# A change to a kernel

A Trainium2 kernel in raw Bass. Each change is traced through the code before it is run; then its result is given, and at the end why.

## The inputs

The reference program's inputs, by name, type and shape:

~~~text
x: float32 [32, 64, 128]
ctx_512: float32 [32, 64, 64]
itok_BxS2xS_0_7: int32 [32, 64, 64]
L0_attn_W_dkv: float32 [128, 32]
L0_attn_W_uk: float32 [32, 512]
L0_attn_W_uv: float32 [32, 512]
L0_attn_W_dq: float32 [128, 64]
L0_attn_W_uq: float32 [64, 512]
L0_attn_W_qr: float32 [64, 256]
L0_attn_W_kr: float32 [128, 32]
L0_attn_W_out: float32 [512, 128]
L0_attn_idx_wq: float32 [128, 256]
L0_attn_idx_wk: float32 [128, 64]
L0_attn_idx_w: float32 [4]
L0_attn_raw_delta: float32 [16]
L0_xattn_proj_in: float32 [8, 256, 128]
L0_xattn_proj_out: float32 [8, 128, 256]
L0_ffn_router_w: float32 [8, 128]
L0_ffn_router_b: float32 [8]
L0_ffn_w1: float32 [8, 1024, 128]
L0_ffn_b1: float32 [8, 1024]
L0_ffn_w2: float32 [8, 128, 512]
L0_ffn_b2: float32 [8, 128]
L1_attn_in_proj_w: float32 [512, 128]
L1_attn_conv_w: float32 [256, 4]
L1_attn_conv_b: float32 [256]
L1_attn_x_proj_w: float32 [40, 256]
L1_attn_dt_proj_w: float32 [256, 8]
L1_attn_dt_proj_b: float32 [256]
L1_attn_A_log: float32 [256, 16]
L1_attn_D: float32 [256]
L1_attn_conv_wb: float32 [256, 4]
L1_attn_conv_bb: float32 [256]
L1_attn_x_proj_wb: float32 [40, 256]
L1_attn_dt_proj_wb: float32 [256, 8]
L1_attn_dt_proj_bb: float32 [256]
L1_attn_A_b_log: float32 [256, 16]
L1_attn_D_b: float32 [256]
L1_attn_out_proj_w: float32 [128, 256]
L1_xattn_ln1_g: float32 [128]
L1_xattn_ln1_b: float32 [128]
L1_xattn_ln2_g: float32 [128]
L1_xattn_ln2_b: float32 [128]
L1_xattn_a1_wq: float32 [16, 128, 32]
L1_xattn_a1_wk: float32 [16, 128, 32]
L1_xattn_a1_wv: float32 [16, 128, 32]
L1_xattn_a1_li1_w: float32 [512, 128]
L1_xattn_a1_li1_b: float32 [128]
L1_xattn_a1_lnx_g: float32 [128]
L1_xattn_a1_lnx_b: float32 [128]
L1_xattn_a1_lny_g: float32 [128]
L1_xattn_a1_lny_b: float32 [128]
L1_xattn_a1_ln3_g: float32 [128]
L1_xattn_a1_ln3_b: float32 [128]
L1_xattn_a1_li2_w: float32 [128, 512]
L1_xattn_a1_li2_b: float32 [512]
L1_xattn_a1_li3_w: float32 [512, 128]
L1_xattn_a1_li3_b: float32 [128]
L1_xattn_a2_wq: float32 [16, 128, 32]
L1_xattn_a2_wk: float32 [16, 64, 32]
L1_xattn_a2_wv: float32 [16, 64, 32]
L1_xattn_a2_li1_w: float32 [512, 128]
L1_xattn_a2_li1_b: float32 [128]
L1_xattn_a2_lnx_g: float32 [128]
L1_xattn_a2_lnx_b: float32 [128]
L1_xattn_a2_lny_g: float32 [64]
L1_xattn_a2_lny_b: float32 [64]
L1_xattn_a2_ln3_g: float32 [128]
L1_xattn_a2_ln3_b: float32 [128]
L1_xattn_a2_li2_w: float32 [128, 512]
L1_xattn_a2_li2_b: float32 [512]
L1_xattn_a2_li3_w: float32 [512, 128]
L1_xattn_a2_li3_b: float32 [128]
L1_ffn_g_info: float32 [12, 2, 128]
L1_ffn_W_qkv: float32 [128, 384]
L1_ffn_W_proj: float32 [128, 128]
L1_ffn_b_proj: float32 [128]
~~~

## The kernel

This version passes the check below. Parts that the changes do not touch are left out, as marked.

~~~python
from contextlib import ExitStack, contextmanager
import numpy as np
import concourse.bass as bass
from concourse import mybir
F32 = mybir.dt.float32
BF16 = mybir.dt.bfloat16
I32 = mybir.dt.int32
ALU = mybir.AluOpType
ACT = mybir.ActivationFunctionType
AX = mybir.AxisListType.X
P = 128
SEQ = 64
NSEQ = 32
TOK = SEQ * NSEQ
CH = 512
NCH = TOK // CH
BCH = CH // SEQ
PAIR = 2 * SEQ
NPAIR = CH // PAIR
BIG = float(2.0 ** 100)
EXPERTS = 8
STATE = 16
REG = 5
def rope_tables():
    half = 16
# ... lines 26 to 133 left out
def pack(parts):
    where, at = {}, 0
# ... lines 136 to 139 left out
    whole = np.zeros((P, at), np.float32)
    for name, a in parts.items():
        rows, c, shape = where[name]
        whole[:rows, c:c + int(np.prod(shape))] = a.reshape(rows, -1)
    return whole, where
class Core:
    def __init__(self, nc, ctx):
        self.nc, self.ctx, self.sems, self.w = nc, ctx, [], {}
    def keep(self, name, shape, dt=F32):
        return self.ctx.enter_context(self.nc.sbuf_tensor(name, shape, dt))
    def sem(self, name):
        s = self.stage_ctx.enter_context(self.nc.semaphore(name))
        self.sems.append(s)
        return s
# ... lines 154 to 163 left out
class Count:
    def __init__(self, eng, sem):
        self.eng, self.sem, self.n = eng, sem, 0
    def __call__(self, ins):
        self.n += 1
        ins.then_inc(self.sem, 1)
        self.eng.wait_ge(self.sem, self.n)
def groups(ap, k=SEQ):
    return ap.rearrange("p (g k) -> p g k", k=k)
def spread(ap, n):
    return ap.unsqueeze(2).to_broadcast([ap.shape[0], ap.shape[1], n])
def layer_norm(k, tag, outs, src=None, total=None, rows=P, halves=2):
# ... lines 176 to 178 left out
    summed, centered, squared, meaned, rooted, chain = (k.sem(f"{tag}_{s}") for s in (
        "summed", "centered", "squared", "meaned", "rooted", "chain"))
    with ExitStack() as ctx:
# ... lines 182 to 186 left out
        cut = lambda t, h: t[0:rows, h * n:(h + 1) * n]
# ... lines 188 to 190 left out
        def _(pe):
            for h in range(halves):
                if total:
                    pe.wait_ge(summed, h + 1)
                nc.tensor.matmul(cps(h), center[0:rows], cut(z, h), start=True, stop=True).then_inc(centered, 1)
            for h in range(halves):
                pe.wait_ge(squared, h + 1)
                nc.tensor.matmul(vps(h), mean[0:rows], cut(sq, h), start=True, stop=True).then_inc(meaned, 1)
        @block.scalar
        def _(act):
            for h in range(halves):
                act.wait_ge(centered, h + 1)
                nc.scalar.activation(cut(sq, h), cps(h), ACT.Square).then_inc(squared, 1)
            for h in range(halves):
                act.wait_ge(meaned, h + 1)
                nc.scalar.activation(cut(rstd, h), vps(h), ACT.Ln, bias=w["eps"][0:rows]).then_inc(rooted, 1)
                act.wait_ge(rooted, 2 * h + 1)
                nc.scalar.activation(cut(rstd, h), cut(rstd, h), ACT.Exp, scale=-0.5).then_inc(rooted, 1)
        @block.vector
        def _(dve):
            link = Count(dve, chain)
            for h in range(halves if total else 0):
                parts = total["parts"]
                for i, part in enumerate(parts):
                    dst = cut(z, h)
                    first = cut(total["psum"], h) if i == 0 else dst
                    if i == 0 and total.get("bias") is not None:
                        ins = nc.vector.scalar_tensor_tensor(dst, first, total["bias"], cut(part, h), ALU.add, ALU.add)
                    else:
                        ins = nc.vector.tensor_tensor(dst, first, cut(part, h), ALU.add)
                    if i + 1 < len(parts):
                        link(ins)
                ins.then_inc(summed, 1)
            for h in range(halves):
                dve.wait_ge(rooted, 2 * h + 2)
                for dst, gain, shift in outs:
                    if gain is None:
                        nc.vector.tensor_tensor(cut(dst, h), cps(h), cut(rstd, h), ALU.mult)
                    else:
                        link(nc.vector.scalar_tensor_tensor(cut(tmp, h), cps(h), gain, cut(rstd, h), ALU.mult, ALU.mult))
# ... lines 231 to 393 stand in the diff
    with nc.Block() as block:
        @block.sync
        def _(sp):
            for name, _ in PACKS:
                sp.dma_start(k.packs[name][:, :], aps[name]).then_inc(loaded, 16)
            sp.wait_ge(loaded, 16 * len(PACKS))
    for name, _ in PACKS:
        for part, (rows, at, shape) in where[name].items():
            n = int(np.prod(shape))
            ap = k.packs[name][0:rows, at:at + n]
            if len(shape) == 2:
                ap = ap.rearrange("p (a b) -> p a b", b=shape[1])
            if len(shape) == 3:
                ap = ap.rearrange("p (a b c) -> p a b c", b=shape[1], c=shape[2])
            k.w[part] = ap
def setup(k):
    nc, w = k.nc, k.w
    wq = k.keep("wq0", [64, 8, 96])
    wvo = k.keep("wvo0", [P, 2, P])
    rope = k.keep("rope", [64, SEQ])
    decay = k.keep("decay", [P, 2, 2, STATE])
    guide = k.keep("guide", [P, 2])
    foldb = k.keep("foldb", [96, 32], BF16)
    k.w.update(wq0=wq, wvo0=wvo, rope=rope, decay=decay, guide=guide, foldb=foldb)
    s_pe, s_act, s_dve = k.sem("setup_pe"), k.sem("setup_act"), k.sem("setup_dve")
    with nc.sbuf_tensor("turn", [64, 8], F32) as turn, nc.sbuf_tensor("unit", [P, 4], F32) as unit, \
            nc.sbuf_tensor("ropet", [64, SEQ], F32) as ropet, nc.Block() as block:
# ... lines 421 to 428 left out
            ins.then_inc(s_pe, 1)
            pe.wait_ge(s_act, 1)
            nc.tensor.matmul(k.ps[2][:, 0:1], w["heads8"], unit[:, 0:1], start=True, stop=True).then_inc(s_pe, 1)
        @block.scalar
        def _(act):
            link = Count(act, s_act)
            link(nc.scalar.activation(unit[:, 0:1], w["qg"], ACT.Square))
            act.wait_ge(s_pe, 2)
            link(nc.scalar.activation(unit[:, 1:2], k.ps[2][:, 0:1], ACT.Ln))
            link(nc.scalar.activation(unit[:, 2:3], unit[:, 1:2], ACT.Exp, scale=-0.5))
            for d in range(2):
                link(nc.scalar.activation(decay[:, d], w[f"alog{d}"], ACT.Exp))
            link(nc.scalar.activation(turn[:, 0:1], w["delta"], ACT.Exp, scale=-1.0))
            nc.scalar.activation(wq[:, :, 64:96], k.ps[0][0:64, 0:256].rearrange("p (h c) -> p h c", h=8), ACT.Copy)
            link(nc.scalar.activation(wvo[:, :, :], k.ps[1][:, 0:256].rearrange("p (t c) -> p t c", t=2), ACT.Copy))
            act.wait_ge(s_dve, 3)
            link(nc.scalar.activation(turn[:, 4:5], turn[:, 3:4], ACT.Sin))
            link(nc.scalar.activation(turn[:, 5:6], turn[:, 2:3], ACT.Sin, scale=3.141592))
        @block.vector
        def _(dve):
            link = Count(dve, s_dve)
            dve.wait_ge(s_act, 6)
# ... lines 451 to 457 stand in the diff
            link(nc.vector.tensor_copy(wq[:, :, 0:64], w["qr4"]))
            dve.wait_ge(s_act, 9)
            link(nc.vector.tensor_tensor(turn[:, 6:7], turn[:, 5:6], turn[:, 5:6], ALU.mult))
            link(nc.vector.tensor_scalar(turn[:, 7:8], turn[:, 6:7], -2.0, 1.0, ALU.mult, ALU.add))
            link(nc.vector.tensor_scalar(ropet[:, :], w["ropeU"], turn[:, 7:8], None, ALU.mult))
            link(nc.vector.scalar_tensor_tensor(rope[:, :], w["ropeW"], turn[:, 4:5], ropet[:, :], ALU.mult, ALU.add))
def attn0(k):
    nc, w, X = k.nc, k.w, k.X
    with ExitStack() as ctx:
        sb = lambda n, s: ctx.enter_context(nc.sbuf_tensor(f"a0_{n}", s, F32))
        lat, Q, K, V, O = sb("lat", [64, CH]), sb("q", [96, 4, BCH, 2, SEQ]), sb("k", [96, CH]), sb("v", [P, NPAIR, 32]), sb("o", [P, 2, CH])
        with nc.sbuf_tensor("a0_soft", [64, 2, CH], F32) as soft, nc.sbuf_tensor("a0_kr", [64, CH], F32) as kr:
            raw, latd, bounded, logd, turned, vdone, folded = (k.sem(f"a0_{s}") for s in (
                "raw", "latd", "bounded", "logd", "turned", "vdone", "folded"))
            chain, achain = k.sem("a0_chain"), k.sem("a0_achain")
            table = w["rope"][:, :].unsqueeze(1).to_broadcast([64, BCH, SEQ])
            bank = lambda i: k.ps[i % 4]
            with nc.Block() as block:
                @block.tensor
                def _(pe):
                    nc.tensor.matmul(k.ps[4][0:64, :], w["wdq"], X[:, :], start=True, stop=True).then_inc(latd, 1)
                    nc.tensor.matmul(bank(0)[0:96, :], w["wkv"], X[:, :], start=True, stop=True).then_inc(raw, 1)
                    for p in range(NPAIR):
                        ins = nc.tensor.matmul(k.ps[5][:, 32 * p:32 * p + 32], X[:, p * PAIR:(p + 1) * PAIR], w["wkv"][:, 64:96],
# ... lines 482 to 484 left out
                    for h in range(8):
                        if h >= 3:
                            pe.wait_ge(turned, h - 2)
                        nc.tensor.matmul(bank(h + 1)[0:96, :], w["wq0"][:, h, :], lat[:, :], start=True, stop=True).then_inc(raw, 1)
                    pe.wait_ge(turned, 1)
                    nc.tensor.matmul(k.ps[6][0:64, :], w["fold64"], kr[:, :], start=True, stop=True).then_inc(folded, 1)
                @block.scalar
                def _(act):
                    act.wait_ge(latd, 1)
                    nc.scalar.activation(lat[:, :], k.ps[4][0:64, :], ACT.Copy).then_inc(latd, 1)
                    link = Count(act, achain)
                    for i in range(9):
                        dst = groups(K[64:96, :]) if i == 0 else Q[64:96, (i - 1) // 2, :, (i - 1) % 2, :]
# ... lines 498 to 500 left out
                        nc.scalar.activation(soft[:, i % 2, :], soft[:, i % 2, :], ACT.Ln, bias=1.0).then_inc(logd, 1)
# ... lines 502 to 506 left out
                def _(dve):
                    link = Count(dve, chain)
                    def bound(i):
                        dve.wait_ge(raw, i + 1)
                        nc.vector.tensor_scalar(soft[:, i % 2, :], bank(i)[0:64, :], 40.0, None, ALU.min).then_inc(bounded, 1)
                    bound(0)
                    for i in range(9):
# ... lines 514 to 517 left out
                        dst = groups(kr[:, :]) if i == 0 else Q[0:64, (i - 1) // 2, :, (i - 1) % 2, :]
                        ins = nc.vector.tensor_tensor(dst, groups(soft[:, i % 2, :]), table, ALU.mult)
                        ins.then_inc(turned, 1)
                        dve.wait_ge(turned, i + 1)
        attention(k, "a0a", Q, K, V, float(96 ** -0.5), True, O)
        done = k.sem("a0_out")
# ... lines 524 to 529 left out
def moe(k):
    nc, w, X = k.nc, k.w, k.X
    sent, picked, gated, gates_sb, hidden, scaled = (k.sem(f"moe_{s}") for s in (
        "sent", "picked", "gated", "gates_sb", "hidden", "scaled"))
    NT = 2 * EXPERTS
    with ExitStack() as ctx:
        sb = lambda n, s, dt=F32: ctx.enter_context(nc.sbuf_tensor(f"moe_{n}", s, dt))
# ... lines 537 to 546 left out
        def _(pe):
            def hide(i):
                if i >= 4:
                    pe.wait_ge(scaled, i - 3)
                nc.tensor.matmul(k.ps[i % 4][:, :], w["pin"][:, i * P:(i + 1) * P], X[:, :], start=True, stop=True).then_inc(hidden, 1)
            hide(0)
            hide(1)
            for e in range(EXPERTS):
# ... lines 555 to 557 left out
                for s in range(2):
                    rows = slice(64 * s, 64 * s + 64)
# ... lines 560 to 569 left out
        def _(act):
            for e in range(EXPERTS):
                act.wait_ge(gated, e + 1)
                b = 4 + 2 * (e % 2)
                dst = gate[:, e, :].rearrange("p (n s q) -> p s n q", s=2, q=SEQ)
# ... lines 575 to 578 left out
        def _(dve):
            dve.wait_ge(sent, 32)
            for e in range(EXPERTS):
                nc.vector.scalar_tensor_tensor(mine[:, e, :], pick[:, :], float(e), weight[:, :], ALU.is_equal,
                                               ALU.mult).then_inc(picked, 1)
            for i in range(NT):
                dve.wait_ge(hidden, i + 1)
                dve.wait_ge(gates_sb, i // 2 + 1)
                nc.vector.scalar_tensor_tensor(H[:, i % 4, :], k.ps[i % 4][:, :], 0.0, gate[:, i // 2, :], ALU.max,
                                               ALU.mult).then_inc(scaled, 1)
    layer_norm(k, "moen", [(X, None, None)], total={"z": k.Z, "psum": k.ps[7], "parts": [X]})
def ffn(k):
    nc, w, X = k.nc, k.w, k.X
    T = CH // P
    with ExitStack() as ctx:
        sb = lambda n, s, dt=F32: ctx.enter_context(nc.sbuf_tensor(f"ffn_{n}", s, dt))
        L, hot, eq, hot2 = (sb(n, [P, T, EXPERTS]) for n in ("l", "hot", "eq", "hot2"))
        best, second, pr, ex = (sb(n, [P, T]) for n in ("best", "second", "pr", "ex"))
        G = sb("g", [P, EXPERTS, T])
        gate, S, H, O, acc = (sb("gate", [P, EXPERTS, CH]), sb("s", [P, 2, CH]), sb("h", [P, 2, 4, CH]), sb("o", [P, 2, CH]),
                              sb("acc", [P, CH]))
        logits, chain, raised, chosen, gated, gates_sb = (k.sem(f"ffn_{s}") for s in (
            "logits", "chain", "raised", "chosen", "gated", "gates_sb"))
        with nc.Block() as block:
# ... lines 603 to 616 left out
            def _(act):
                act.wait_ge(chain, 13)
                nc.scalar.activation(ex[:, :], ex[:, :], ACT.Exp).then_inc(raised, 1)
                for e in range(EXPERTS):
                    act.wait_ge(gated, e + 1)
                    nc.scalar.activation(gate[:, e, :], k.ps[1 + e % 2][:, :], ACT.Copy).then_inc(gates_sb, 1)
            @block.vector
            def _(dve):
# ... lines 625 to 646 left out
                tt(G[:, :, :].rearrange("p e t -> p t e"), hot[:, :, :], hot2[:, :, :], ALU.add).then_inc(chosen, 1)
        up, silud, hidden, down, weighed, summed = (k.sem(f"ffn_{s}") for s in (
            "up", "silud", "hidden", "down", "weighed", "summed"))
        with nc.Block() as block:
            @block.tensor
            def _(pe):
# ... lines 653 to 659 left out
                for e in range(EXPERTS):
                    for f in range(4):
# ... lines 662 to 664 left out
                        for half in range(2):
                            at = e * 1024 + (4 * half + f) * P
# ... lines 667 to 681 left out
            def _(dve):
                def weigh(e):
                    dve.wait_ge(down, e + 1)
                    if e >= 2:
                        dve.wait_ge(summed, e - 1)
                    nc.vector.scalar_tensor_tensor(O[:, e % 2, :], k.ps[4 + e % 2][:, :], w["b2"][:, e:e + 1], gate[:, e, :],
                                                   ALU.add, ALU.mult).then_inc(weighed, 1)
                for e in range(EXPERTS):
                    if e >= 2:
                        dve.wait_ge(down, e - 1)
                    for f in range(4):
                        i = 4 * e + f
                        dve.wait_ge(silud, i + 1)
                        nc.vector.scalar_tensor_tensor(H[:, e % 2, f, :], k.ps[2 + i % 2][:, :], w["b1"][:, e, 4 + f:5 + f],
                                                       S[:, i % 2, :], ALU.add, ALU.mult).then_inc(hidden, 1)
# ... lines 697 to 700 left out
            def _(pool):
                for e in range(EXPERTS):
# ... lines 703 to 705 left out
                    else:
                        pool.wait_ge(summed, e)
                        nc.gpsimd.tensor_tensor(acc[:, :], acc[:, :], O[:, e % 2, :], ALU.add).then_inc(summed, 1)
        layer_norm(k, "ffnn", [(X, None, None)], total={"z": k.Z, "psum": acc, "parts": [X]})
def mamba(k):
    nc, w, X = k.nc, k.w, k.X
    with ExitStack() as ctx:
        sb = lambda n, s, dt=F32: ctx.enter_context(nc.sbuf_tensor(f"mb_{n}", s, dt))
        U, ZS = sb("u", [P, 2, 2, CH]), sb("zs", [P, 2, 2, CH])
        back = lambda ap: groups(ap)[:, :, ::-1]
        turned, cleared, inx, inz, padded, convd, chain, actd = (k.sem(f"mb_{s}") for s in (
            "turned", "cleared", "inx", "inz", "padded", "convd", "chain", "actd"))
        with nc.sbuf_tensor("mb_xr", [P, CH], F32) as XR, nc.sbuf_tensor("mb_pad", [P, 4, BCH, SEQ + 3], F32) as pad, \
                nc.sbuf_tensor("mb_conv", [P, 2, CH], F32) as conv, nc.Block() as block:
            @block.tensor
            def _(pe):
                for i in range(4):
                    d, t = divmod(i, 2)
                    if i == 2:
                        pe.wait_ge(turned, 1)
                    src = XR if d else X
                    nc.tensor.matmul(k.ps[i][:, :], w["inT"][:, t * P:(t + 1) * P], src[:, :], start=True, stop=True).then_inc(inx, 1)
# ... lines 728 to 733 left out
            def _(act):
                for i in range(4):
                    act.wait_ge(inx, i + 1)
                    nc.scalar.activation(pad[:, i, :, 3:], groups(k.ps[i][:, :]), ACT.Copy).then_inc(padded, 1)
                for i in range(4):
                    d, t = divmod(i, 2)
                    act.wait_ge(inz, i + 1)
                    nc.scalar.activation(ZS[:, d, t, :], k.ps[4 + i][:, :], ACT.Silu)
                for i in range(4):
                    d, t = divmod(i, 2)
                    act.wait_ge(convd, i + 1)
                    nc.scalar.activation(U[:, d, t, :], conv[:, i % 2, :], ACT.Silu, bias=w[f"convb{d}"][:, t:t + 1]).then_inc(actd, 1)
                nc.scalar.preload_act_table_set("natural_log_exp_and_others")
            @block.vector
            def _(dve):
                link = Count(dve, chain)
                nc.vector.tensor_copy(groups(XR[:, :]), back(X[:, :])).then_inc(turned, 1)
                dve.wait_ge(cleared, 1)
                for i in range(4):
                    d, t = divmod(i, 2)
                    dve.wait_ge(padded, i + 1)
                    if i >= 2:
                        dve.wait_ge(actd, i - 1)
                    cw, dst = w[f"convw{d}"], groups(conv[:, i % 2, :])
                    link(nc.vector.tensor_scalar(dst, pad[:, i, :, 0:SEQ], cw[:, t, 0:1], None, ALU.mult))
                    for j in range(1, 4):
                        ins = nc.vector.scalar_tensor_tensor(dst, pad[:, i, :, j:j + SEQ], cw[:, t, j:j + 1], dst, ALU.mult, ALU.add)
                        if j < 3:
                            link(ins)
# ... lines 763 to 769 stand in the diff
            def _(pe):
                for d in range(2):
                    for t in range(2):
                        ins = nc.tensor.matmul(k.ps[d][0:104, :], w[f"xproj{d}"][:, t, :], U[:, d, t, :], start=t == 0, stop=t == 1)
                    ins.then_inc(xproj, 1)
                for d in range(2):
                    pe.wait_ge(cut, d + 1)
                    for t in range(2):
                        nc.tensor.matmul(k.ps[2 + 2 * d + t][:, :], w[f"dtw{d}"][96:104, t * P:(t + 1) * P], low[96:104, d, :],
                                         start=True, stop=True, tile_position=(96, 0)).then_inc(rates, 1)
            @block.scalar
            def _(act):
                for d in range(2):
                    act.wait_ge(xproj, d + 1)
                    nc.scalar.activation(low[96:104, d, :], k.ps[d][96:104, :], ACT.Copy).then_inc(cut, 1)
                link = Count(act, achain)
                for i in range(4):
                    d, t = divmod(i, 2)
                    act.wait_ge(rated, i + 1)
                    link(nc.scalar.activation(DT[:, d, t, :], DT[:, d, t, :], ACT.Exp))
                    nc.scalar.activation(DT[:, d, t, :], DT[:, d, t, :], ACT.Ln, bias=1.0).then_inc(soft, 1)
            @block.vector
            def _(dve):
                link = Count(dve, bchain)
                for d in range(2):
                    dve.wait_ge(xproj, d + 1)
                    link(nc.vector.tensor_copy(BC[:, d, :], k.ps[d][0:96, :]))
                    link(nc.vector.tensor_tensor(low[0:96, d, :], k.ps[d][0:96, :], BC[:, d, :], ALU.subtract))
                    nc.vector.tensor_copy(BC[32:64, d, :], low[32:64, d, :])
                    link(nc.vector.tensor_copy(mid[64:96, d, :], low[64:96, d, :]))
                    nc.vector.tensor_tensor(BC[64:96, d, :], low[64:96, d, :], mid[64:96, d, :], ALU.subtract)
                    for t in range(2):
                        i = 2 * d + t
                        dve.wait_ge(rates, i + 1)
                        nc.vector.tensor_scalar(DT[:, d, t, :], k.ps[2 + i][:, :], w[f"dtb{d}"][:, t:t + 1], 40.0, ALU.add,
                                                ALU.min).then_inc(rated, 1)
                for i in range(4):
                    d, t = divmod(i, 2)
# ... lines 808 to 842 stand in the diff
                    d, n = divmod(i, STATE)
                    act.wait_ge(ins_rep, i + 1)
                    if i >= 2:
                        act.wait_ge(fed_in, i - 1)
                    nc.scalar.activation(bR[:, i % 2, :], k.ps[i % 2][:, :], ACT.Copy).then_inc(in_sb, 1)
                    if i >= 2:
                        act.wait_ge(ran, i - 1)
                    for t in range(2):
                        ins = nc.scalar.activation(dA[:, i % 2, t * CH:(t + 1) * CH], DT[:, d, t, :], ACT.Exp,
                                                   scale=w["decay"][:, d, t, n:n + 1])
                    ins.then_inc(decayed, 1)
            @block.gpsimd
            def _(pool):
                for i in range(NI):
                    d, n = divmod(i, STATE)
                    pool.wait_ge(in_sb, i + 1)
                    if i >= 2:
# ... lines 860 to 872 stand in the diff
                    dve.wait_ge(ran, i + 1)
                    dve.wait_ge(outs_rep, i + 1)
                    if i >= 2:
                        dve.wait_ge(added, i - 1)
                    nc.vector.tensor_tensor(hC[:, i % 2, :].rearrange("p (t c) -> p t c", t=2),
                                            st[:, :].rearrange("p (t c) -> p t c", t=2),
                                            k.ps[2 + i % 2][:, :].unsqueeze(1).to_broadcast([P, 2, CH]), ALU.mult).then_inc(read, 1)
        skipped, gatedy, outd, dchain = (k.sem(f"mb_{s}") for s in ("skipped", "gatedy", "outd", "dchain"))
        with nc.Block() as block:
            @block.vector
            def _(dve):
                for i in range(4):
                    d, t = divmod(i, 2)
                    nc.vector.scalar_tensor_tensor(DU[:, d, t, :], U[:, d, t, :], w[f"dskip{d}"][:, t:t + 1], k.ps[4 + i][:, :],
                                                   ALU.mult, ALU.add).then_inc(skipped, 1)
                link = Count(dve, dchain)
                dve.wait_ge(outd, 1)
                link(nc.vector.tensor_tensor(k.Z[:, :], k.ps[0][:, :], X[:, :], ALU.add))
                dve.wait_ge(outd, 2)
                link(nc.vector.tensor_tensor(groups(k.Z[:, :]), groups(k.Z[:, :]), back(k.ps[1][:, :]), ALU.add))
            @block.gpsimd
            def _(pool):
                for i in range(4):
                    d, t = divmod(i, 2)
                    pool.wait_ge(skipped, i + 1)
                    nc.gpsimd.tensor_tensor(DU[:, d, t, :], DU[:, d, t, :], ZS[:, d, t, :], ALU.mult).then_inc(gatedy, 1)
# ... lines 899 to 907 left out
def project(k, tag, jobs):
    nc = k.nc
    done, by_act, by_dve = (k.sem(f"{tag}_{s}") for s in ("done", "by_act", "by_dve"))
    bank = lambda i, dst: k.ps[i % 8][:dst.shape[0], 0:dst.shape[1]]
    with nc.Block() as block:
# ... lines 913 to 921 left out
        def _(act):
            for i in range(0, len(jobs), 2):
                act.wait_ge(done, i + 1)
                nc.scalar.activation(jobs[i][0], bank(i, jobs[i][0]), ACT.Copy).then_inc(by_act, 1)
        @block.vector
        def _(dve):
            for i in range(1, len(jobs), 2):
                dve.wait_ge(done, i + 1)
                nc.vector.tensor_copy(jobs[i][0], bank(i, jobs[i][0])).then_inc(by_dve, 1)
def mha(k, m, tag, x, xn, yn, yrows, masked, xo, parts, outs):
    nc, w = k.nc, k.w
    y = lambda t: t[0:yrows]
    with ExitStack() as ctx:
        sb = lambda n, s: ctx.enter_context(nc.sbuf_tensor(f"{tag}_{n}", s, F32))
        O = sb("o", [P, 4, CH])
        with nc.sbuf_tensor(f"{tag}_q", [P, 4, CH], F32) as Q, nc.sbuf_tensor(f"{tag}_k", [P, 4, CH], F32) as K, \
                nc.sbuf_tensor(f"{tag}_v", [P, NPAIR, 512], F32) as V:
# ... lines 939 to 948 left out
    with nc.sbuf_tensor(f"{tag}_hn", [P, CH], F32) as hn, nc.sbuf_tensor(f"{tag}_h", [P, 4, CH], F32) as H:
        layer_norm(k, f"{tag}_n3", [(hn, w[m + "ln3_g"], w[m + "ln3_b"])],
                   total={"z": xo, "psum": k.ps[7], "bias": w[m + "li1_b"], "parts": [x]})
        up, gelud = k.sem(f"{tag}_up"), k.sem(f"{tag}_gelud")
# ... lines 953 to 967 left out
def cross(k):
    nc, w, X = k.nc, k.w, k.X
    with ExitStack() as ctx:
        sb = lambda n, s: ctx.enter_context(nc.sbuf_tensor(f"ca_{n}", s, F32))
        x1, x3, xn, yn, xo, context = (sb(n, [P, CH]) for n in ("x1", "x3", "xn", "yn", "xo", "context"))
        sent = k.sem("ca_sent")
# ... lines 974 to 984 left out
def similarity(k):
    nc, w, X = k.nc, k.w, k.X
    names = ("queried", "squared", "summed", "rooted", "aligned", "similar", "kept")
    queried, squared, summed, rooted, aligned, similar, kept = (k.sem(f"si_{s}") for s in names)
    cols = bass.ds(k.chunk * CH, CH)
    with nc.sbuf_tensor("si_sq", [P, CH], F32) as sq, nc.sbuf_tensor("si_r", [P, CH], F32) as root, nc.Block() as block:
        @block.tensor
        def _(pe):
            nc.tensor.matmul(k.ps[0][:, :], w["qnat"], X[:, :], start=True, stop=True).then_inc(queried, 1)
# ... lines 994 to 998 left out
        def _(act):
# ... lines 1000 to 1004 left out
            nc.scalar.activation(root[:, :], root[:, :], ACT.Exp, scale=-0.5).then_inc(rooted, 1)
        @block.sync
        def _(sp):
            sp.dma_start(k.final[:, cols], X[:, :]).then_inc(kept, 16)
            sp.wait_ge(kept, 16)
        @block.vector
        def _(dve):
            dve.wait_ge(rooted, 2)
            nc.vector.tensor_tensor(root[:, :], root[:, :], k.ps[0][:, :], ALU.mult).then_inc(aligned, 1)
            dve.wait_ge(similar, 1)
            nc.vector.tensor_copy(k.sim[:, cols], k.ps[2][0:2, :])
def last(k):
# ... lines 1017 to 1019 left out
    with k.stage():
        chain, cleared = k.sem("cl_chain"), k.sem("cl_cleared")
        with nc.sbuf_tensor("cl_span", [2, 4], F32) as span, nc.Block() as block:
# ... lines 1023 to 1037 left out
    with nc.Fori(0, NCH) as chunk:
        with k.stage():
            cols = bass.ds(chunk * CH, CH)
            with ExitStack() as ctx:
                sb = lambda n, s: ctx.enter_context(nc.sbuf_tensor(f"la_{n}", s, F32))
                O, X, Z = sb("o", [P, 4, CH]), k.X, k.Z
                qm, km = sb("qm", [2, CH]), sb("km", [2, CH])
                with nc.sbuf_tensor("la_q", [P, 4, CH], F32) as Q, nc.sbuf_tensor("la_k", [P, 4, CH], F32) as K, \
                        nc.sbuf_tensor("la_v", [P, NPAIR, 512], F32) as V:
                    fetched, mchain = k.sem("la_fetched"), k.sem("la_mchain")
                    with nc.Block() as block:
                        @block.sync
                        def _(sp):
                            sp.dma_start(X[:, :], k.final[:, cols]).then_inc(fetched, 16)
# ... lines 1052 to 1065 left out
                    with nc.Block() as block:
                        @block.vector
                        def _(dve):
                            for j in range(4):
                                rows = slice(32 * j, 32 * j + 32)
                                src = Q[rows, :, :].rearrange("p t (b q) -> p t b q", q=SEQ)[:, :, :, 0:REG]
# ... lines 1072 to 1080 left out
            stored = k.sem("stored")
            with nc.Block() as block:
                @block.sync
                def _(sp):
                    sp.dma_start(k.aps["out"][:, cols], k.X[:, :]).then_inc(stored, 16)
                    sp.wait_ge(stored, 16)
STAGES = [attn0, moe, ffn, mamba, cross, similarity]
def build(nc, where, aps, upto=99):
    with ExitStack() as ctx:
        k = Core(nc, ctx)
        psum = ctx.enter_context(nc.psum_tensor("psum", [P, 8, 512], F32))
        k.ps_all = psum
        k.ps = [psum[:, i, :] for i in range(8)]
# ... lines 1094 to 1098 left out
        k.X, k.Z = k.keep("X", [P, CH]), k.keep("Z", [P, CH])
        k.final = nc.dram_tensor("between", (P, TOK), F32, kind="Internal").ap()
        k.sim = k.keep("sim", [2, TOK])
        with nc.Fori(0, NCH) as chunk:
            k.chunk = chunk
            with k.stage():
                sent = k.sem("x_sent")
                with nc.Block() as block:
                    @block.sync
                    def _(sp):
                        sp.dma_start(k.X[:, :], aps["xT"][:, bass.ds(chunk * CH, CH)]).then_inc(sent, 16)
# ... lines 1110 to 1116 left out
            if upto < 6:
                with k.stage():
                    stored = k.sem("x_stored")
# ... lines 1120 to 1135 left out
    for n, src in (("gatew", a["ctx_512"]), ("pick", a["itok_BxS2xS_0_7"])):
# ... lines 1137 to 1145 left out
~~~

## The check

Each version is built for the chip and then run in the instruction-level simulator with its race detector on. The run must end, and the outputs must be finite and agree with the reference within bounds. A version can fail by a data race, a semaphore race, a deadlock, NaN or inf, wrong values, a read of memory that it has not written, or a refusal by the build. The simulator fills memory that was never written with NaN and refuses most reads of bytes that still belong to an earlier tile.

## Change 1, to the kernel above

~~~diff
--- before.py
+++ after.py
@@ -231,163 +231,173 @@
                         link(nc.vector.tensor_scalar(cut(dst, h), cut(tmp, h), shift, None, ALU.add))
 def attention(k, tag, q, key, v, scale, narrow, out, masked=False, regs=None):
     nc, w = k.nc, k.w
-    G = 8 if narrow else 16
-    NX = 2 if regs is not None else 0
+    G = 8
+    W = G * SEQ
+    X = PAIR if regs is not None else 0
     NT = 2 if narrow else 4
+    PARTS = 1 if narrow else 2
+    NI = NPAIR * PARTS
+    extra = lambda i: X and i % PARTS == 0
     scored, lowered, expd, maskd, normed, turned, turned_sb, mixed, mixed_sb, chain = (k.sem(f"{tag}_{s}") for s in (
         "scored", "lowered", "expd", "maskd", "normed", "turned", "turned_sb", "mixed", "mixed_sb", "chain"))
     with ExitStack() as ctx:
         sb = lambda n, s: ctx.enter_context(nc.sbuf_tensor(f"{tag}_{n}", s, F32))
-        prob = sb("prob", [P, 2, (G + NX) * SEQ])
-        kept = sb("kept", [P, 2, G * SEQ]) if masked else prob
-        probT = sb("probT", [P, 2, (G + NX) * SEQ])
-        top = sb("top", [P, 2, G + NX])
-        whole = sb("whole", [P, 2, G + NX])
+        prob = sb("prob", [P, 2, W + X])
+        kept = sb("kept", [P, 2, W]) if masked else prob
+        probT = sb("probT", [P, 2, W])
+        extraT = sb("extraT", [P, 2, X]) if X else None
+        top = sb("top", [P, 2, G + X // SEQ])
+        whole = sb("whole", [P, 2, G + X // SEQ])
         block = ctx.enter_context(nc.Block())
-        def score_views(p):
-            if narrow:
-                return [(groups(k.ps[p % 2][:, 0:512]), 0)]
-            views = [(k.ps_all[:, 0:4, 0:256].rearrange("p n (g k) -> p n g k", k=SEQ), 0)]
-            if NX:
-                views.append((groups(k.ps[0][:, 256:256 + NX * SEQ]), G))
-            return views
-        def turn_bank(p, c):
-            if narrow:
-                return k.ps[2 + p % 2][:, c * P:(c + 1) * P]
-            if c == 8:
-                return k.ps[1][:, 256:384]
-            return k.ps[4 + c // 4][:, c % 4 * P:(c % 4 + 1) * P]
+        def scores_of(i):
+            return k.ps[i % 2][:, 0:W] if narrow else k.ps_all[:, 2 * (i % 2):2 * (i % 2) + 2, 0:256]
+        extra_scores, extra_turned = k.ps[0][:, 256:256 + X], k.ps[1][:, 256:256 + X]
+        turn_bank = lambda i: k.ps[(2 if narrow else 4) + i % 2]
         def mix(p, b):
-            base = (4 if narrow else 6) + b
-            n = NT * SEQ
-            return k.ps[base][:, p % 2 * n:(p % 2 + 1) * n].rearrange("p (t q) -> p t q", t=NT)
+            bank = 4 + 2 * (p % 2) + b if narrow else 6 + b
+            return k.ps[bank][:, 0:NT * SEQ].rearrange("p (t q) -> p t q", t=NT)
         @block.tensor
         def _(pe):
-            def score(p):
-                if narrow and p >= 2:
-                    pe.wait_ge(lowered, p - 1)
-                if not narrow and p >= 1:
-                    pe.wait_ge(lowered, p)
+            def score(i):
+                p, part = divmod(i, PARTS)
+                if i >= 2:
+                    pe.wait_ge(lowered, i - 1)
+                    if extra(i - 2):
+                        pe.wait_ge(turned_sb, i - 1)
                 for b in range(2):
                     tok = slice(p * PAIR + b * SEQ, p * PAIR + (b + 1) * SEQ)
                     if narrow:
                         for hp in range(4):
-                            ins = nc.tensor.matmul(k.ps[p % 2][:, hp * P + b * SEQ:hp * P + (b + 1) * SEQ],
-                                                   q[:, hp, 2 * p + b].rearrange("r h q -> r (h q)"), key[:, tok], start=True, stop=True)
+                            ins = nc.tensor.matmul(k.ps[i % 2][:, hp * P + b * SEQ:hp * P + (b + 1) * SEQ],
+                                                   q[:, hp, 2 * p + b].rearrange("r h q -> r (h q)"), key[:, tok],
+                                                   start=True, stop=True)
                         continue
                     for t in range(4):
-                        for j in range(4):
+                        for j in range(2 * part, 2 * part + 2):
                             at = (t // 2) * P + b * SEQ
-                            ins = nc.tensor.matmul(k.ps[j][t % 2 * 64:t % 2 * 64 + 64, at:at + SEQ],
+                            ins = nc.tensor.matmul(k.ps[2 * part + j % 2][t % 2 * 64:t % 2 * 64 + 64, at:at + SEQ],
                                                    q[32 * j:32 * j + 32, t, tok], key[32 * j:32 * j + 32, t, tok],
                                                    start=True, stop=True)
-                        if NX:
-                            ins = nc.tensor.matmul(k.ps[0][32 * t:32 * t + 32, 256 + b * SEQ:256 + (b + 1) * SEQ],
+                        if extra(i):
+                            ins = nc.tensor.matmul(extra_scores[32 * t:32 * t + 32, b * SEQ:(b + 1) * SEQ],
                                                    regs[:, t, 2 * p + b, :], key[:, t, tok], start=True, stop=True)
                 ins.then_inc(scored, 1)
-            score(0)
-            for p in range(NPAIR):
-                if p + 1 < NPAIR:
-                    score(p + 1)
-                pe.wait_ge(normed, p + 1)
-                if p >= (2 if narrow else 1):
-                    pe.wait_ge(turned_sb, p - 1 if narrow else p)
-                for c in range((G + NX) // 2):
-                    src = prob if c >= G // 2 else kept
-                    ins = nc.tensor.transpose(turn_bank(p, c), src[:, p % 2, c * P:(c + 1) * P], w["ident"])
+            def turn(i):
+                pe.wait_ge(normed, i + 1)
+                if i >= 2:
+                    pe.wait_ge(turned_sb, i - 1)
+                for c in range(4):
+                    ins = nc.tensor.transpose(turn_bank(i)[:, c * P:(c + 1) * P], kept[:, i % 2, c * P:(c + 1) * P], w["ident"])
+                if extra(i):
+                    ins = nc.tensor.transpose(extra_turned, prob[:, i % 2, W:], w["ident"])
                 ins.then_inc(turned, 1)
-                pe.wait_ge(turned_sb, p + 1)
-                if p >= 2:
-                    pe.wait_ge(mixed_sb, p - 1)
+            def weigh(i):
+                p, part = divmod(i, PARTS)
+                pe.wait_ge(turned_sb, i + 1)
+                before = 2 if narrow else 1
+                if p >= before and part == 0:
+                    pe.wait_ge(mixed_sb, p - before + 1)
                 for b in range(2):
                     rows = slice(b * SEQ, (b + 1) * SEQ)
                     for t in range(NT):
-                        for j in range(4):
+                        for j in range(4) if narrow else range(2 * part, 2 * part + 2):
                             h = 4 * t + j
                             if narrow:
                                 vh, c, half = v[rows, p, :], h // 2, h % 2
                             else:
-                                vh, c, half = v[rows, p, 32 * h:32 * h + 32], 2 * j + t // 2, t % 2
+                                vh, c, half = v[rows, p, 32 * h:32 * h + 32], 2 * (j % 2) + t // 2, t % 2
                             at = c * P + half * SEQ
                             o = mix(p, b)[32 * j:32 * j + 32, t, :]
-                            ins = nc.tensor.matmul(o, vh, probT[rows, p % 2, at:at + SEQ], start=True, stop=not NX,
+                            ins = nc.tensor.matmul(o, vh, probT[rows, i % 2, at:at + SEQ], start=True, stop=not X,
                                                    tile_position=(b * SEQ, 32 * j))
-                            if NX:
-                                at = 8 * P + 32 * t + REG * j
-                                ins = nc.tensor.matmul(o[:, 0:REG], vh, probT[rows, p % 2, at:at + REG], start=False,
+                            if X:
+                                at = 32 * t + REG * j
+                                ins = nc.tensor.matmul(o[:, 0:REG], vh, extraT[rows, p % 2, at:at + REG], start=False,
                                                        stop=True, tile_position=(b * SEQ, 32 * j))
                 ins.then_inc(mixed, 1)
+            score(0)
+            score(1)
+            for i in range(NI):
+                turn(i)
+                if i + 2 < NI:
+                    score(i + 2)
+                weigh(i)
         @block.vector
         def _(dve):
             link = Count(dve, chain)
-            def lower(p):
-                dve.wait_ge(scored, p + 1)
-                if p >= 2:
-                    dve.wait_ge(turned, p - 1)
-                for view, g0 in score_views(p):
-                    n = G if g0 == 0 else NX
-                    dst = top[:, p % 2, g0:g0 + n]
-                    if len(view.shape) == 4:
-                        dst = dst.rearrange("p (n g) -> p n g", n=4)
-                    ins = nc.vector.tensor_reduce(dst, view, AX, ALU.max)
+            def lower(i):
+                dve.wait_ge(scored, i + 1)
+                if i >= 2:
+                    dve.wait_ge(turned, i - 1)
+                    if masked:
+                        dve.wait_ge(maskd, i - 1)
+                n = 1 if narrow else 2
+                four = lambda a: a.rearrange("p (n g k) -> p n g k", n=n, k=SEQ)
+                src = four(scores_of(i)) if narrow else scores_of(i).rearrange("p n (g k) -> p n g k", k=SEQ)
+                tops = top[:, i % 2, 0:G].rearrange("p (n g) -> p n g", n=n)
+                ins = nc.vector.tensor_reduce(tops, src, AX, ALU.max)
+                if extra(i):
+                    ins = nc.vector.tensor_reduce(top[:, i % 2, G:], groups(extra_scores), AX, ALU.max)
                 link(ins)
-                for view, g0 in score_views(p):
-                    n = G if g0 == 0 else NX
-                    if len(view.shape) == 4:
-                        for j in range(4):
-                            ins = nc.vector.tensor_tensor(groups(prob[:, p % 2, j * 256:(j + 1) * 256]), view[:, j],
-                                                          spread(top[:, p % 2, 4 * j:4 * j + 4], SEQ), ALU.subtract)
-                    else:
-                        ins = nc.vector.tensor_tensor(groups(prob[:, p % 2, g0 * SEQ:(g0 + n) * SEQ]), view,
-                                                      spread(top[:, p % 2, g0:g0 + n], SEQ), ALU.subtract)
+                ins = nc.vector.tensor_tensor(four(prob[:, i % 2, 0:W]), src,
+                                              tops.unsqueeze(3).to_broadcast([P, n, G // n, SEQ]), ALU.subtract)
+                if extra(i):
+                    ins = nc.vector.tensor_tensor(groups(prob[:, i % 2, W:]), groups(extra_scores),
+                                                  spread(top[:, i % 2, G:], SEQ), ALU.subtract)
                 ins.then_inc(lowered, 1)
-            def norm(p):
-                dve.wait_ge(expd, p + 1)
-                link(nc.vector.tensor_reduce(whole[:, p % 2, :], groups(prob[:, p % 2, :]), AX, ALU.add))
-                link(nc.vector.reciprocal(whole[:, p % 2, :], whole[:, p % 2, :]))
-                if NX:
-                    link(nc.vector.tensor_scalar(whole[:, p % 2, 0:G], whole[:, p % 2, 0:G], w["regscale"], None, ALU.mult))
-                    link(nc.vector.tensor_scalar(whole[:, p % 2, G:], whole[:, p % 2, G:], 0.5, None, ALU.mult))
+            def norm(i):
+                n = W + (X if extra(i) else 0)
+                g = n // SEQ
+                dve.wait_ge(expd, i + 1)
+                link(nc.vector.tensor_reduce(whole[:, i % 2, 0:g], groups(prob[:, i % 2, 0:n]), AX, ALU.add))
+                link(nc.vector.reciprocal(whole[:, i % 2, 0:g], whole[:, i % 2, 0:g]))
+                if X:
+                    ins = nc.vector.tensor_scalar(whole[:, i % 2, 0:G], whole[:, i % 2, 0:G], w["regscale"], None, ALU.mult)
+                    if extra(i):
+                        ins = nc.vector.tensor_scalar(whole[:, i % 2, G:], whole[:, i % 2, G:], 0.5, None, ALU.mult)
+                    link(ins)
                 if masked:
-                    dve.wait_ge(maskd, p + 1)
-                nc.vector.tensor_tensor(groups(kept[:, p % 2, :]), groups(kept[:, p % 2, :]),
-                                        spread(whole[:, p % 2, :], SEQ), ALU.mult).then_inc(normed, 1)
+                    dve.wait_ge(maskd, i + 1)
+                nc.vector.tensor_tensor(groups(kept[:, i % 2, 0:n]), groups(kept[:, i % 2, 0:n]),
+                                        spread(whole[:, i % 2, 0:g], SEQ), ALU.mult).then_inc(normed, 1)
             lower(0)
-            for p in range(NPAIR):
-                if p + 1 < NPAIR:
-                    lower(p + 1)
-                norm(p)
+            for i in range(NI):
+                if i + 1 < NI:
+                    lower(i + 1)
+                norm(i)
         @block.gpsimd
         def _(pool):
-            for p in range(NPAIR if masked else 0):
-                pool.wait_ge(expd, p + 1)
-                if p >= 2:
-                    pool.wait_ge(turned, p - 1)
-                nc.gpsimd.tensor_tensor(groups(kept[:, p % 2, :]), groups(prob[:, p % 2, :]),
+            for i in range(NI if masked else 0):
+                pool.wait_ge(expd, i + 1)
+                if i >= 2:
+                    pool.wait_ge(turned, i - 1)
+                nc.gpsimd.tensor_tensor(groups(kept[:, i % 2, :]), groups(prob[:, i % 2, :]),
                                         w["later"].unsqueeze(1).to_broadcast([P, G, SEQ]), ALU.mult).then_inc(maskd, 1)
+        def output(p, act):
+            act.wait_ge(mixed, (p + 1) * PARTS)
+            for b in range(2):
+                ins = nc.scalar.activation(out[:, :, p * PAIR + b * SEQ:p * PAIR + (b + 1) * SEQ], mix(p, b), ACT.Copy)
+            ins.then_inc(mixed_sb, 1)
         @block.scalar
         def _(act):
-            def exp(p):
-                act.wait_ge(lowered, p + 1)
-                nc.scalar.activation(prob[:, p % 2, :], prob[:, p % 2, :], ACT.Exp, scale=scale).then_inc(expd, 1)
+            def exp(i):
+                n = W + (X if extra(i) else 0)
+                act.wait_ge(lowered, i + 1)
+                nc.scalar.activation(prob[:, i % 2, 0:n], prob[:, i % 2, 0:n], ACT.Exp, scale=scale).then_inc(expd, 1)
             exp(0)
-            for p in range(NPAIR):
-                if p + 1 < NPAIR:
-                    exp(p + 1)
-                act.wait_ge(turned, p + 1)
-                if p >= 2:
-                    act.wait_ge(mixed, p - 1)
-                if narrow:
-                    nc.scalar.activation(probT[:, p % 2, :], k.ps[2 + p % 2][:, 0:512], ACT.Copy).then_inc(turned_sb, 1)
-                else:
-                    if NX:
-                        nc.scalar.activation(probT[:, p % 2, 8 * P:], k.ps[1][:, 256:384], ACT.Copy)
-                    nc.scalar.activation(probT[:, p % 2, 0:8 * P].rearrange("p (n c) -> p n c", n=2),
-                                         k.ps_all[:, 4:6, :], ACT.Copy).then_inc(turned_sb, 1)
-                act.wait_ge(mixed, p + 1)
-                for b in range(2):
-                    ins = nc.scalar.activation(out[:, :, p * PAIR + b * SEQ:p * PAIR + (b + 1) * SEQ], mix(p, b), ACT.Copy)
-                ins.then_inc(mixed_sb, 1)
+            for i in range(NI):
+                p, part = divmod(i, PARTS)
+                if i + 1 < NI:
+                    exp(i + 1)
+                act.wait_ge(turned, i + 1)
+                if i >= 2:
+                    act.wait_ge(mixed, i - 1)
+                if extra(i):
+                    nc.scalar.activation(extraT[:, p % 2, :], extra_turned, ACT.Copy)
+                nc.scalar.activation(probT[:, i % 2, :], turn_bank(i)[:, :], ACT.Copy).then_inc(turned_sb, 1)
+                if i >= 1 and (i - 1) % PARTS == PARTS - 1:
+                    output((i - 1) // PARTS, act)
+            output(NPAIR - 1, act)
 def load(k, aps, where):
     nc = k.nc
     loaded = k.sem("loaded")
@@ -451,7 +461,7 @@
             link(nc.vector.tensor_scalar(turn[:, 1:2], turn[:, 0:1], 1.0, None, ALU.add))
             link(nc.vector.reciprocal(turn[:, 2:3], turn[:, 1:2]))
             link(nc.vector.tensor_scalar(turn[:, 3:4], turn[:, 2:3], 2 * 3.141592, -3.141592, ALU.mult, ALU.add))
-            link(nc.vector.tensor_scalar(decay[:, :], decay[:, :], -1.0, None, ALU.mult))
+            link(nc.vector.tensor_scalar(decay[:, :], decay[:, :], -1.0, -1e-20, ALU.mult, ALU.min))
             link(nc.vector.scalar_tensor_tensor(guide[:, 0:1], w["qg"], 1.0 / 16, unit[:, 2:3], ALU.mult, ALU.mult))
             link(nc.vector.tensor_copy(guide[:, 1:2], guide[:, 0:1]))
             link(nc.vector.tensor_copy(foldb[:, :], w["fold"]))
@@ -763,7 +773,7 @@
                     ins.then_inc(convd, 1)
         DT, DU = sb("dt", [P, 2, 2, CH]), sb("du", [P, 2, 2, CH])
         BC = sb("bc", [96, 2, CH], BF16)
-        xproj, cut, rates, rated, soft, fed = (k.sem(f"mb_{s}") for s in ("xproj", "cut", "rates", "rated", "soft", "fed"))
+        xproj, cut, rates, rated, soft = (k.sem(f"mb_{s}") for s in ("xproj", "cut", "rates", "rated", "soft"))
         bchain, achain = k.sem("mb_bchain"), k.sem("mb_achain")
         with nc.sbuf_tensor("mb_low", [104, 2, CH], F32) as low, nc.sbuf_tensor("mb_mid", [96, 2, CH], BF16) as mid, nc.Block() as block:
             @block.tensor
@@ -808,35 +818,44 @@
                     dve.wait_ge(soft, i + 1)
                     link(nc.vector.scalar_tensor_tensor(DT[:, d, t, :], k.ps[2 + i][:, :], w[f"dtb{d}"][:, t:t + 1], DT[:, d, t, :],
                                                         ALU.add, ALU.max))
-                    nc.vector.tensor_tensor(DU[:, d, t, :], DT[:, d, t, :], U[:, d, t, :], ALU.mult).then_inc(fed, 1)
+                    link(nc.vector.tensor_tensor(DU[:, d, t, :], DT[:, d, t, :], U[:, d, t, :], ALU.mult))
+                    nc.vector.memset(DT[:, d, t, ::SEQ], BIG)
         NI = 2 * STATE
-        ins_rep, outs_rep, in_sb, decayed, started, fed_in, ran, read, added = (k.sem(f"mb_{s}") for s in (
-            "ins_rep", "outs_rep", "in_sb", "decayed", "started", "fed_in", "ran", "read", "added"))
+        ins_rep, outs_rep, in_sb, decayed, fed_in, ran, read, added = (k.sem(f"mb_{s}") for s in (
+            "ins_rep", "outs_rep", "in_sb", "decayed", "fed_in", "ran", "read", "added"))
         with nc.sbuf_tensor("mb_da", [P, 2, 2 * CH], F32) as dA, nc.sbuf_tensor("mb_dbu", [P, 2, 2 * CH], F32) as dBu, \
                 nc.sbuf_tensor("mb_st", [P, 2 * CH], F32) as st, nc.sbuf_tensor("mb_hc", [P, 2, 2 * CH], F32) as hC, \
                 nc.sbuf_tensor("mb_br", [P, 2, CH], F32) as bR, nc.Block() as block:
             @block.tensor
             def _(pe):
-                def replicate(i):
+                def rep_in(i):
                     d, n = divmod(i, STATE)
                     if i >= 2:
                         pe.wait_ge(in_sb, i - 1)
                     nc.tensor.matmul(k.ps[i % 2][:, :], w["foldb"][:, n:n + 1].to_broadcast([96, P]), BC[:, d, :], start=True,
                                      stop=True).then_inc(ins_rep, 1)
+                def rep_out(i):
+                    d, n = divmod(i, STATE)
                     if i >= 2:
                         pe.wait_ge(read, i - 1)
                     nc.tensor.matmul(k.ps[2 + i % 2][:, :], w["foldb"][:, 16 + n:17 + n].to_broadcast([96, P]), BC[:, d, :],
                                      start=True, stop=True).then_inc(outs_rep, 1)
-                replicate(0)
-                for i in range(NI):
+                def add(i):
                     d, n = divmod(i, STATE)
-                    if i + 1 < NI:
-                        replicate(i + 1)
                     pe.wait_ge(read, i + 1)
                     for t in range(2):
                         ins = nc.tensor.matmul(k.ps[4 + 2 * d + t][:, :], w["ident"], hC[:, i % 2, t * CH:(t + 1) * CH],
                                                start=n == 0, stop=n == STATE - 1)
                     ins.then_inc(added, 1)
+                for i in range(2):
+                    rep_in(i)
+                    rep_out(i)
+                for i in range(NI):
+                    if i + 2 < NI:
+                        rep_in(i + 2)
+                    if i + 2 < NI:
+                        rep_out(i + 2)
+                    add(i)
             @block.scalar
             def _(act):
                 for i in range(NI):
@@ -860,13 +879,11 @@
                         pool.wait_ge(ran, i - 1)
                     nc.gpsimd.tensor_tensor(dBu[:, i % 2, :].rearrange("p (t c) -> p t c", t=2), DU[:, d],
                                             bR[:, i % 2, :].unsqueeze(1).to_broadcast([P, 2, CH]), ALU.mult).then_inc(fed_in, 1)
-                    pool.wait_ge(decayed, i + 1)
-                    nc.gpsimd.memset(dA[:, i % 2, ::SEQ], 0.0).then_inc(started, 1)
             @block.vector
             def _(dve):
                 for i in range(NI):
                     dve.wait_ge(fed_in, i + 1)
-                    dve.wait_ge(started, i + 1)
+                    dve.wait_ge(decayed, i + 1)
                     if i >= 1:
                         dve.wait_ge(read, i)
                     nc.vector.tensor_tensor_scan(st[:, :], dA[:, i % 2, :], dBu[:, i % 2, :], 0.0, ALU.mult, ALU.add).then_inc(ran, 1)
~~~

### Trace

1. The diff, hunk by hunk.
- `attention`, sizes: `G = 8`, `W = 512`, `PARTS` 1 (narrow) or 2, `NI` 4 or 8; `prob`, `kept`, `probT` shrink; new `extraT`; new views `scores_of`, `extra_scores` (bank 0, columns 256..384), `extra_turned` (bank 1, columns 256..384), `turn_bank`, `mix`.
- `attention`, TensorE: `score`, `turn`, `weigh` per `i`; order `score(0)`, `score(1)`, then `turn(i)`, `score(i + 2)`, `weigh(i)`.
- `attention`, VectorE, GpSimd, ScalarE: indexed by `i`; `output(p)` issued one trip late.
- `setup`: `decay` gets a `min` with `-1e-20`.
- `mamba`: `fed` removed; `DU` product linked; `memset` of `DT[:, d, t, ::SEQ]` to `BIG`.
- - `mamba` scan: `started` and the GpSimd memset of `dA` removed; `replicate` split into `rep_in`, `rep_out`, and the accumulating matmuls of the loop body put into `add`; the scan waits on `decayed`.

2. Narrow attention (`a0a`, not masked, `X = 0`), met first in the run. Scores use banks 0/1, turns 2/3, and `mix` uses `4 + 2 * (p % 2) + b`, banks 4..7. Can the TensorE order block? `turn(0)` waits `normed >= 1`; `norm(0)` follows `lower(1)`, which needs `scored >= 2`, given by `score(1)` ahead of the loop. `score(2)` waits `lowered >= 1`, so bank 0 has been read by `lower(0)`. `lower(2)` waits `scored >= 3`, `turned >= 1`, both given before `turn(1)`. `weigh(2)` into banks 4/5 waits `mixed_sb >= 1`; `output(0)` is issued in ScalarE trip 1 after `turned >= 2` and waits `mixed >= 1`. `weigh(3)` waits `mixed_sb >= 2`, `output(1)` in trip 2. The final `output(3)` waits `mixed >= 4`. Every wait has its increment earlier in some stream, and each bank has one owner at a time.

3. Wide scores. The writer is `k.ps[2 * part + j % 2]` with `part = i % 2`; the reader is `k.ps_all[:, 2 * (i % 2):2 * (i % 2) + 2, 0:256]`. They match: even `i` banks 0/1 with `j` 0/1, odd `i` banks 2/3 with `j` 2/3. Each `j` is its own 32-row tile and has its own bank. `score(i)` waits `lowered >= i - 1`, which is `lower(i - 2)`, the last reader of those banks. In `prob` the block `2 * (j % 2) + t // 2` holds partitions `(t % 2, q)` and columns `(b, key)`; after the transpose `at = c * P + half * SEQ` with the same `c` picks it. The indices agree.

4. Wide `mix`, banks `6 + b`, with no slot per `p`. Does `weigh` overwrite before `output`? `weigh(2)` (`p = 1`, `part = 0`) waits `mixed_sb >= 1`. `output(0)` is issued in ScalarE trip 2, since `(2 - 1) % 2 == 1`, after `turned >= 3`, and waits `mixed >= 2`. TensorE has issued `weigh(1)` and `turn(2)` before `weigh(2)`, so there is no cycle. `weigh(3)` follows `weigh(2)` and writes other quadrants (`32 * j`). `output(3)` waits `mixed >= 8 = NI`. With `X`, the `start=False` matmul directly follows its own `start=True` matmul in the same quadrant, so the bits it adds on are set.

5. `probT` and `extraT`. The copy in trip `i` waits `mixed >= i - 1`, `weigh(i - 2)`, the last reader of slot `i % 2`. `extraT[:, p % 2]` written at `i = 4` (`p = 2`) needs `weigh(0)` and `weigh(1)` done; `mixed >= 3` covers both. `kept[:, i % 2, 0:n]` with `n = 640` would exceed a masked `kept` of width 512; the call with `regs` is left out, so whether `masked` is also set there cannot be read.

6. The `regs` path: `extra_turned` lies in bank 1, as before, a score bank for even `i`. Who touches bank 1, and when?
- `score(0)` writes columns 0..256; `lower(0)` reads them.
- `turn(0)` writes columns 256..384 after `normed >= 1`, hence after `lower(0)`.
- ScalarE trip 0 reads `extra_turned` after `turned >= 1`, then the `probT` copy increments `turned_sb` to 1.
- `score(2)` writes bank 1 again. `extra(0)` is true, so `pe.wait_ge(turned_sb, i - 1)` asks for 1.
The increment is on the instruction after the `extraT` copy, on the same engine. The Trainium skill page "PSUM — Partial Sum Buffer" states that the ScalarE queue is strict FIFO and that an increment on an engine instruction fires at its completion; the earlier access here is a read of another bank. That wait keeps TensorE off bank 1. `lower(2)` reads bank 1 after `scored >= 3`, which is after that copy. `turn(2)` follows `normed >= 3`, after `lower(2)`. `score(4)` waits `turned_sb >= 3`. Odd `i` uses banks 2/3 and 5 only. `extra_scores` in bank 0 is read in `lower(i)` and rewritten after `lowered >= i + 1`.

7. VectorE in `lower` and `norm`. Two reduces precede one `link(ins)`, whose wait is on the later one; the two `tensor_scalar` in `norm` write disjoint columns of `whole` and are linked once. Each read of `top` and `whole` thus follows a wait on the last writer of an in-order engine. `lower(i)` rewrites `prob` slot `i % 2` after `turned >= i - 1` and, when masked, `maskd >= i - 1`, which covers the GpSimd read. The subtract has `src` `[P, 2, 4, 64]` from PSUM and a broadcast from SBUF: one PSUM input, three free dimensions.

8. Reset through `BIG`. `DU = DT * U` is linked, so the memset cannot overtake that read. The memset has no increment; its reader, the ScalarE `Exp`, is in the next `nc.Block()`, the same boundary that already carried `DU` to GpSimd, since no printed line waited on `fed`. Values: `decay <= -1e-20`, and `2**100 * 1e-20` is about `1.27e10`, so `Exp` receives `-1.27e10` or lower and gives 0. Overflow would need `|decay| > 2**28`; the values of `alog` are not printed. Columns 0, 64, ... of each `t` half equal the old `dA[:, i % 2, ::SEQ]`, as `CH` is a multiple of 64. `DT` has no later printed reader.

9. Scan order. The removed waits are `decayed` on GpSimd and `started` on VectorE; the scan now waits `decayed >= i + 1` itself, and the rewrite of `dA` waits `ran >= i - 1`. `rep_in(i + 2)` waits `in_sb >= i + 1`; `rep_out(i + 2)` waits `read >= i + 1`. Can trip 0 block? `read` 1 needs `outs_rep >= 1`, issued before the loop. Trip 2: the `hC` product waits `added >= 1`, `add(0)`, issued in trip 0. Trip 31 only adds, after `read >= 32`. `add(i)` accumulates in banks 4..7, which no `rep_` matmul touches.

10. Weighing. No wait lacks its increment, and SBUF use falls in `attention`. The riskiest new access is `score(i + 2)` writing bank 1 while ScalarE reads `extra_turned`; `if extra(i - 2): pe.wait_ge(turned_sb, i - 1)` closes it. Smaller risks remain in the `BIG` exponent and the unprinted `regs` call. The version should pass.

Verdict before the run: it passes the check (chance of passing: 77 in 100).

### Result

The version passed the check.

## Why change 1 passed

A near version failed with a data race:

~~~text
PsumBankConflict: PSUM bank conflict (core 0): PE WRITE(psum) and the earlier Activation READ(psum) both use PSUM bank 4, partitions 0-31, and nothing orders them: the earlier instruction is Activation instruction #46 and engine PE is only synchronized with Activation instructions through #45.
Prior Instruction I-569 : ACT Activation wait:S[a0a_mixed]>=1 out=[dt.float32@a0_o_set:[[1024, 128], [512, 2], [1, 64]]] in=[dt.float32@psum_set+2048:[[4096, 128], [1, 128]], 0, 1, 0] func=ActivationFunctionType.Copy 
[cut]
~~~

From that version to this one:

~~~diff
--- before.py
+++ after.py
@@ -255,6 +255,6 @@
         turn_bank = lambda i: k.ps[(2 if narrow else 4) + i % 2]
         def mix(p, b):
-            n = NT * SEQ
-            return k.ps[(4 if narrow else 6) + b][:, p % 2 * n:(p % 2 + 1) * n].rearrange("p (t q) -> p t q", t=NT)
+            bank = 4 + 2 * (p % 2) + b if narrow else 6 + b
+            return k.ps[bank][:, 0:NT * SEQ].rearrange("p (t q) -> p t q", t=NT)
         @block.tensor
         def _(pe):
@@ -263,4 +263,6 @@
                 if i >= 2:
                     pe.wait_ge(lowered, i - 1)
+                    if extra(i - 2):
+                        pe.wait_ge(turned_sb, i - 1)
                 for b in range(2):
                     tok = slice(p * PAIR + b * SEQ, p * PAIR + (b + 1) * SEQ)
@@ -293,6 +295,7 @@
                 p, part = divmod(i, PARTS)
                 pe.wait_ge(turned_sb, i + 1)
-                if p >= 2 and part == 0:
-                    pe.wait_ge(mixed_sb, p - 1)
+                before = 2 if narrow else 1
+                if p >= before and part == 0:
+                    pe.wait_ge(mixed_sb, p - before + 1)
                 for b in range(2):
                     rows = slice(b * SEQ, (b + 1) * SEQ)
~~~

The change issues `output(p)` one trip late on ScalarE, so the copy out of the `mix` banks can overlap the next `weigh` on TensorE. The Trainium skill page "PSUM — Partial Sum Buffer" gives the rule: two engines on one bank and 32-partition quadrant at once collide, even on disjoint columns.

In the near version `mix(p, b)` put pairs 0 and 1 in one bank, `4 + b`, split only by columns through `p % 2 * n`, and `weigh` waited on `mixed_sb` only for `p >= 2`. The message names an Activation copy into `a0_o` from bank 4 waiting on `a0a_mixed >= 1`, which is `output(0)`. The TensorE writer is cut off; it is likely `weigh(1)`, whose first matmul writes bank 4, partitions 0-31, after only `turned_sb >= 2`, incremented by the copy just before `output(0)`.

Here `bank = 4 + 2 * (p % 2) + b` sends narrow pair 1 to banks 6/7, and `weigh(2)` re-enters banks 4/5 after `mixed_sb >= 1`. The wide path keeps banks 6/7, so `before = 1` makes each pair wait for the previous `output`; its failure without that is not run. The original kernel shared these banks too, protected because `output(p)` preceded the copy that `pe.wait_ge(turned_sb, p + 1)` of the next pair awaited.

The trace in hindsight. The forecast was right. Steps 2 and 4 decided it, following `mix` to banks 4..7 and the `mixed_sb` waits, without noting that the delayed `output` made the separate banks, or a wait for the previous `output`, necessary. Step 10 ranked the bank 1 access riskiest, while the near run failed on bank 4.

Step 6 is false in "Odd `i` uses banks 2/3 and 5 only": `weigh` at odd `i` also writes banks 6/7; bank 1 stays untouched. Step 3 is false where it calls `lower(i - 2)` the last reader of the score banks: with `regs`, ScalarE reads `extra_turned` in bank 1 after it, as step 6 itself traces.

Step 5 rested on the left-out `regs` call. Step 8 rested on unprinted `alog` values and assumed no left-out line waited on `fed`. The pass settles these for the simulator and these inputs, not for the chip.

To carry over. When a PSUM evacuation is moved later in a raw Bass pipeline, list the matmuls that can now run beside it and check them by bank and quadrant, not by column. Slots that differ only in columns of one bank and that two engines use need an order between the engines, such as a semaphore wait, or separate banks or quadrants.
